# Four-layer transformer encoder, routed expert layers and a rotary attention block

A Trainium2 kernel in raw Bass, and a series of changes to it. Each change is traced through the code, then its result is given.

The kernel runs eight jobs of 512 rows through four encoder layers, a round of routed experts, a rotary attention pass and a second round of experts. The Pool engine scatters normalised rows into `x_rows` by indirect DMA, the tensor, scalar and vector engines run 23 tiles for each of two groups, and the sync engine loads weights and rows and stores results to `y_rows`. Pool's `gather` then brings expert rows into one of the two halves of `yg`, which share storage with `fp_sb` and `xnR`, and the vector engine's `combine` adds them, weighted, into `xs`. Every engine walks the same static schedule, `iterations` for attention and `tiles_and_steps` for the experts, and counting semaphores such as `y_gathered` and `combined` order the engines.

## The inputs

The reference program's inputs, by name, type and shape:

~~~text
L0_attn_a_x: float32 [8, 512, 128]
L0_attn_a_in_proj_w: float32 [4, 384, 128]
L0_attn_a_in_proj_b: float32 [4, 384]
L0_attn_a_out_proj_w: float32 [4, 128, 128]
L0_attn_a_out_proj_b: float32 [4, 128]
L0_attn_a_ffn1_w: float32 [4, 512, 128]
L0_attn_a_ffn1_b: float32 [4, 512]
L0_attn_a_ffn2_w: float32 [4, 128, 512]
L0_attn_a_ffn2_b: float32 [4, 128]
L0_attn_a_ln1_w: float32 [4, 128]
L0_attn_a_ln1_b: float32 [4, 128]
L0_attn_a_ln2_w: float32 [4, 128]
L0_attn_a_ln2_b: float32 [4, 128]
L0_attn_a_final_w: float32 [128]
L0_attn_a_final_b: float32 [128]
L0_attn_b_W_q: float32 [128, 128]
L0_attn_b_W_k: float32 [128, 128]
L0_attn_b_W_v: float32 [128, 128]
L0_attn_b_W_o: float32 [128, 128]
L0_ffn_centroids: float32 [8, 128]
L0_ffn_Wp: float32 [128, 128]
L0_ffn_bp: float32 [128]
L0_ffn_W1: float32 [8, 128, 512]
L0_ffn_b1: float32 [8, 512]
L0_ffn_W2: float32 [8, 512, 128]
L0_ffn_b2: float32 [8, 128]
~~~

## The kernel

This version passes the check below. Parts that the changes do not touch are left out, as marked.

~~~python
import math
from contextlib import ExitStack
import numpy as np
import concourse.bass as bass
from concourse import mybir
F32 = mybir.dt.float32
BF16 = mybir.dt.bfloat16
ALU = mybir.AluOpType
ACT = mybir.ActivationFunctionType
AX = mybir.AxisListType
P = 128
D = 128
T = 512
TT = T // P
JOBS = 8
H, HD = 16, 8
LAYERS = 4
FT = 4
E = 8
EPS = 1e-5
NEG = -3.0e38
SHIFT = 24.0
N_CONST = 19
ONES_PAIR = float(np.array([0x3F803F80], np.uint32).view(np.float32)[0])
NPART = 3
ROW_ALIBI = NPART * NPART * HD
N_ALIBI = 12
ROW_MAX = 96
ROWS = ROW_MAX + NPART
LOADS = 2 * NPART
PAIRS = H // 2
QUADS = H // 4
CPP = 5
CHUNKS = PAIRS * CPP
CPQ = 2 * CPP
HCOLS = 1536
PCOLS = 1280
SKEW = 2 * CPP
AP_QKV, AP_BV, AP_COL, AP_N = 0, 384, 512, 516
FP_W1, FP_W2, FP_B2, FP_WO, FP_BO, FP_COL, FP_N = 0, 512, 1024, 1152, 1280, 1408, 1414
BP_N = 6 * D
MP_C, MP_WP, MP_BP, MP_B1, MP_N = 0, 8, 136, 137, 137 + 32
GROUPS = 2
GS = JOBS // GROUPS
TILE = 256
CAP = GS * T
TILES = (2 * CAP + E * (TILE - 1)) // TILE
SPARE_TILES = TILES - 2 * CAP // TILE
GROWS = E * CAP + SPARE_TILES * TILE
STEPS = 13
CLEAR = N_ALIBI * H * T // D
CLEARS = -(-GROUPS * GROWS // CLEAR)
def _plain(eng):
    eng.get_value_cache().nocache = True
def hybrid_kernel(nc, x, apack, fpack, final, bpack, mpack, b2e, w1e, w2e,
                  alibi, rope, out, part_scr):
    ctx = ExitStack()
    with ctx:
        def sb(name, shape, dt=F32):
            return ctx.enter_context(nc.sbuf_tensor(name, shape, dt))
        def sem(name):
            return ctx.enter_context(nc.semaphore(name))
# ... lines 63 to 86 left out
        QS = [sb(f"QS{i}", [P, H, T], BF16) for i in range(2)]
        KS = [sb(f"KS{i}", [P, H, T], BF16) for i in range(2)]
        V = [sb(f"V{i}", [P, TT, H, HD + 1]) for i in range(4)]
# ... lines 90 to 107 left out
        OT = sb("OT", [P, QUADS, T])
# ... lines 109 to 115 left out
        R = sb("R", [P, TT, E + 1])
# ... lines 117 to 125 left out
        iota_e = sb("iota_e", [P, TT, E])
        row0 = sb("row0", [P, GROUPS, TT, E])
        iota_m = sb("iota_m", [P, E, E])
        iota_t = sb("iota_t", [P, TILES])
# ... lines 130 to 136 left out
        tab = sb("tab", [P, 4, TILES])
        table = [sb(f"table{n}", [P, 2, TILES], mybir.dt.int32) for n in range(GROUPS)]
        yg = [fp_sb[:, 0:2 * T].rearrange("p (k d) -> p k d", k=2 * TT), xnR[:].rearrange("p n t d -> p (n t) d")]
        x_rows = nc.dram_tensor("x_rows", [GROUPS * GROWS, D], F32, kind="Internal").ap()
        y_rows = nc.dram_tensor("y_rows", [GROUPS * GROWS, D], F32, kind="Internal").ap()
        bank = [ctx.enter_context(nc.psum_tensor(f"bank{i}", [P, T], F32)) for i in range(8)]
# ... lines 143 to 215 left out
        combine_step = sem("combine_step")
        combined = sem("combined")
        rln_step = sem("rln_step")
        rrstd_ready = sem("rrstd_ready")
# ... lines 220 to 245 left out
            def __init__(self, eng, s, n, each):
                self.eng, self.s, self.base, self.each, self.k = eng, s, n * each, each, 0
# ... lines 248 to 253 left out
            def end(self):
                assert self.k == self.each, (self.k, self.each)
        def tiles(buf, J):
            if isinstance(J, int):
                return buf[:, J * TT:(J + 1) * TT, :]
            return buf[:, bass.ds(J * TT, TT), :]
        def tile1(buf, J, t):
            if isinstance(J, int):
                return buf[:, J * TT + t, :]
            return buf[:, bass.ds(J * TT + t, 1), :].rearrange("p a d -> p (a d)")
        A_CHUNKS = [[(0, 0, 3)], [(0, 0, 2), (0, 384, 0)], [(1, 0, 3)], [(1, 0, 2), (1, 384, 0)],
                    [(0, 0, 1), (1, 256, 1)]]
        B_CHUNKS = [[(0, 0, 0)], [(0, 0, 1), (0, 384, 3)], [(1, 0, 0)], [(1, 0, 1), (1, 384, 3)],
                    [(0, 0, 2), (1, 256, 2)]]
        KT_COL = [0, 512, 1024, 896]
        def iteration(b, i, jobs, job_a, job_b, extras, tail):
            for pos in range(CHUNKS):
# ... lines 271 to 276 left out
                if 0 <= i < jobs and job_b:
                    job_b(b, i, pos)
                for what, rel, at in extras:
                    if at == (pos, 1) and 0 <= i + rel < jobs:
                        what(b, i + rel)
                if tail:
                    tail_steps((i - jobs) * CHUNKS + pos, tail)
        def tail_steps(n, route):
            for m in range(GS):
                k, off = divmod(n - TAIL_START - m * STREAM_GAP, STEP_GAP)
                if off == 0 and 0 <= k < STEPS:
                    route(m, k)
        TAIL_START, STREAM_GAP, STEP_GAP = -50, 18, 2
        def iterations(eng, base, jobs, job_a, job_b, extras, tail):
            for i in range(-2, jobs + 1):
                iteration(base, i, jobs, job_a, job_b, extras, tail)
        ROPE_EACH = 4
        ENC = LAYERS * JOBS
        def ln_init(j):
            return [0, 2, 4, 5, 7, 8, 10, 11][j]
        def ln_index(b, j):
            if isinstance(b, int):
                if b == ENC:
                    return LN_B + j
                if j < 4:
                    return [1, 3, 6, 9][j]
            return b + j + JOBS
        LN_B = JOBS + ENC
        XT_B = ENC
        def tiles_and_steps(gg, tile, route, finish=None):
            for i in range(TILES):
                for half_tile in range(2):
                    tile(gg, i, half_tile)
                    if gg % GROUPS == 0:
                        for m in range(GS):
                            k = 2 * i + half_tile - m * 9
                            if 0 <= k < STEPS:
                                route(GS + m, k)
                    elif finish and half_tile and i >= 8 and i % 4 == 0:
                        finish(i // 4 - 2)
        @block.tensor
        def _(pe):
            mm = nc.tensor.matmul
            def transposes(rows_ready, n, made):
                pe.wait_ge(rows_ready, n + 1)
                for t in range(TT):
                    last = nc.tensor.transpose(bankF[:, t * P:(t + 1) * P], xn[:, t, :], ident[:])
                last.then_inc(made, 1)
            def route(round_, m, k):
                S = round_ * JOBS + m
                gg, first = S // GS, S % GS == 0
                if k == 3:
                    pe.wait_ge(rxn_ready, S + 1)
                    if S % JOBS == 0:
                        pe.wait_ge(a_used, CHUNKS * (ENC + round_ * JOBS))
                    else:
                        pe.wait_ge(slots_ready, S)
                    if first and S > 0:
                        pe.wait_ge(table_ready, gg)
                    for t in range(TT):
                        last = nc.tensor.transpose(bankT[:, t * P:(t + 1) * P], xnR[:, S % 2, t, :], ident[:])
                    last.then_inc(rxt_made, 1)
                if k == 5:
                    pe.wait_ge(rxnT_ready, S + 1)
                    mm(bankT[:], mp_sb[:, MP_WP:MP_WP + D], xnT2[:], start=True, stop=True).then_inc(xp_ready, 1)
                if k == 7:
                    pe.wait_ge(cproj_ready, 1)
                    pe.wait_ge(xpT_ready, 2 * (S + 1))
                    for t in range(TT):
                        mm(bankT[:, t * 16:t * 16 + E], xpT[:, t * P:(t + 1) * P], cproj[:], start=True, stop=True)
                        last = mm(bankT[:, t * 16 + E:t * 16 + E + 1], sqT[:, t * P:(t + 1) * P], ones[:, 0:1],
                                  start=True, stop=True)
                    last.then_inc(r_ready, 1)
                if k == 10:
                    pe.wait_ge(sel_ready, S + 1)
                    ranks = bankT[:, 0:TT * E].rearrange("p (t e) -> p t e", t=TT)
                    mm(ranks, lower_b[:], sel_b[:], start=True, stop=False)
                    for d in range(1, TT):
                        last = mm(ranks[:, d:TT, :], ones_b[:], sel_b[:, 0:TT - d, :], start=False,
                                  stop=(first and d == TT - 1))
                    if not first:
                        for t in range(TT):
                            last = mm(ranks[:, t, :], ones_b[:], selsum_b[:], start=False, stop=(t == TT - 1))
                    last.then_inc(rank_made, 1)
                if k == 12 and S % GS == GS - 1:
                    pe.wait_ge(slots_ready, S + 1)
                    mm(bankT[:, 0:E], ones_b[:], selsum_b[:], start=True, stop=True).then_inc(count_made, 1)
            def attention(base, jobs, rope_job):
                def xt(b, j):
                    if j >= 2:
                        pe.wait_ge(mT_ready, b + j - 1)
                    elif j == 1:
                        pe.wait_ge(v_ready, b + 1)
                    transposes(xn_ready, ln_index(b, j), xt_ready)
# ... lines 371 to 394 left out
                def pass_a(b, j, c):
# ... lines 396 to 398 left out
                    if c == 0:
                        if j > 0:
                            pe.wait_ge(a_used, CHUNKS * (b + j))
                    elif j > 0 or c >= 3:
                        pe.wait_ge(a_used, CHUNKS * (b + j) + c - 2)
                    Q, K, bk = QS[j % 2], KS[j % 2], bankA[c % 3]
# ... lines 405 to 446 left out
                def attn_transposes(b, j):
                    pe.wait_ge(norm_done, TT * (b + j + 1))
                    for t in range(TT):
                        last = nc.tensor.transpose(bankR[:, t * P:(t + 1) * P], attn[:, t, :], ident[:])
                    last.then_inc(attnT_made, 1)
# ... lines 452 to 469 left out
                def ffn_xt(b, j):
                    transposes(fxn_ready, b + j, fxt_ready)
# ... lines 472 to 501 left out
                if not rope_job:
                    extras += [(ffn_xt, -1, (24, 1))]
                    extras += [(lambda b, j, ft=ft: ffn_up(b, j, ft), -1, ((26, 27, 27, 29)[ft], 1)) for ft in range(FT)]
                    extras += [(lambda b, j, t=t: ffn_down(b, j, t), -1, (35 + t, 1)) for t in range(TT)]
                iterations(pe, base, jobs, pass_a, pass_b, extras, lambda m, k: route(1 if rope_job else 0, m, k))
            def rows_to_columns(gg, i):
                n = gg * TILES + i
# ... lines 509 to 514 left out
            def down(n):
# ... lines 516 to 522 left out
                last.then_inc(ey_ready, 1)
            def expert_tile(gg, i, half_tile):
                n = gg * TILES + i
                if half_tile:
                    if i >= 1:
                        down(n - 1)
# ... lines 529 to 539 left out
                if i + 1 < TILES:
                    rows_to_columns(gg, i + 1)
            def experts(round_):
                for g in range(GROUPS):
                    tiles_and_steps(round_ * GROUPS + g, expert_tile, lambda m, k: route(round_, m, k))
            pe.wait_ge(const_done, N_CONST)
            pe.wait_ge(pv_clear, 1)
# ... lines 547 to 551 left out
            experts(0)
            pe.wait_ge(ey_added, GROUPS * TILES)
            pe.wait_ge(table_ready, GROUPS)
            attention(ENC, JOBS, True)
            pe.wait_ge(x_added, 2 * (ENC + JOBS) - 1)
            experts(1)
        @block.scalar
        def _(act):
            A = nc.scalar.activation
            def route(round_, m, k):
                S = round_ * JOBS + m
                if k == 4:
                    act.wait_ge(rxt_made, S + 1)
                    A(xnT2[:], bankT[:], ACT.Copy).then_inc(rxnT_ready, 1)
                if k == 6:
                    act.wait_ge(xp_ready, S + 1)
                    if m == 0:
                        act.wait_ge(p3_ready, 2 * (ENC + round_ * JOBS))
                    A(xpT, bankT[:], ACT.Identity, bias=mp_sb[:, MP_BP:MP_BP + 1]).then_inc(xpT_ready, 1)
                    A(sqT, bankT[:], ACT.Square, bias=mp_sb[:, MP_BP:MP_BP + 1]).then_inc(xpT_ready, 1)
            def attention(base, jobs, rope_job):
# ... lines 573 to 608 left out
                def evac_ot(b, j, g):
                    act.wait_ge(pv_done, QUADS * (b + j) + g + 1)
                    if g == 0 and j > 0:
                        act.wait_ge(otT_ready, TT * (b + j))
                    A(OT[:, g, :], bankPV[:], ACT.Copy).then_inc(ot_done, 1)
                def evac_attn(b, j):
                    act.wait_ge(attnT_made, b + j + 1)
                    A(attnT[:], bankR[:], ACT.Copy).then_inc(attnT_ready, 1)
# ... lines 617 to 622 left out
                def ffn_x(b, j):
                    act.wait_ge(fxt_ready, b + j + 1)
                    A(xnT[:], bankF[:], ACT.Identity, bias=fp_sb[:, FP_COL + 1:FP_COL + 2],
                      scale=fp_sb[:, FP_COL:FP_COL + 1]).then_inc(fxnT_ready, 1)
# ... lines 627 to 633 left out
                if not rope_job:
                    extras += [(ffn_x, -1, (25, 1)), (ffn_gelu, -1, (27, 1))]
                iterations(act, base, jobs, None, exps, extras, lambda m, k: route(1 if rope_job else 0, m, k))
            act.wait_ge(const_done, N_CONST)
            act.wait_ge(load_const, 16 * 3)
            attention(0, ENC, False)
            def columns(n):
                act.wait_ge(ex_ready, n + 1)
                A(xcols[n % 2], bankX[:, 0:TILE], ACT.Copy).then_inc(exT_ready, 1)
            def expert_tile(gg, i, half_tile):
                n = gg * TILES + i
                if half_tile:
                    if i + 1 < TILES:
                        columns(n + 1)
# ... lines 648 to 652 left out
                for ft in range(FT):
                    if ft % 2 == 0:
                        act.wait_ge(eh_ready, FT * n + ft + 2)
                    A(hT[n % 2][:, ft, :], bankH[n % 2][ft // 2][:, (ft % 2) * TILE:(ft % 2 + 1) * TILE], ACT.Gelu,
                      bias=B1[n % 3][:, ft:ft + 1]).then_inc(egelu_done, 1)
            def experts(round_):
                for g in range(GROUPS):
                    tiles_and_steps(round_ * GROUPS + g, expert_tile, lambda m, k: route(round_, m, k))
            experts(0)
            for n in range(3):
                act.wait_ge(y_stored[n], 16 * len(range(n, GROUPS * TILES, 3)))
            attention(ENC, JOBS, True)
            experts(1)
        @block.vector
        def _(dve):
            v = nc.vector
            def ln_stats(n, J, steps=ln_step):
                ch = Chain(dve, steps, n, 3)
                for t in range(TT):
                    last = v.bn_stats(stats[:, t, :], tile1(xs, J, t))
                ch.link(last)
                v.tensor_copy(spare[:, 0:1], half[:, 0:1])
                for t in range(TT):
                    last = v.bn_aggr(mv[:, t, :], stats[:, t, :])
                ch.link(last)
                ch.link(v.tensor_scalar(veps[:], mv[:, :, 1], EPS, None, ALU.add), wait=False)
                ch.end()
# ... lines 680 to 688 left out
                for t in range(TT):
                    last = v.bn_stats(rstats[:, t, :], xs[:, M * TT + t, :])
                ch.link(last)
                for t in range(TT):
                    last = v.bn_aggr(rmv[:, t, :], rstats[:, t, :])
                ch.link(last)
                ch.link(v.tensor_scalar(rveps[:], rmv[:, :, 1], EPS, None, ALU.add), wait=False)
                ch.end()
            def final_apply(M):
                rows = xs[:, M * TT:(M + 1) * TT, :]
                ch = Chain(dve, rfin_step, M, 4)
                dve.wait_ge(rrstd_ready, 2 * M + 1)
                for t in range(TT):
                    row = xs[:, M * TT + t, :]
                    last = v.tensor_scalar(row, row, rmv[:, t, 0:1], rrstd[:, t:t + 1], ALU.subtract, ALU.mult)
                ch.link(last)
                fw = fin_sb[:, 0:D].unsqueeze(1).broadcast_to([P, TT, D])
                fb = fin_sb[:, D:2 * D].unsqueeze(1).broadcast_to([P, TT, D])
                ch.link(v.tensor_tensor(rows, rows, fw, ALU.mult))
                ch.link(v.tensor_tensor(rows, rows, fb, ALU.add))
                dve.wait_ge(xr_loaded[M % 2], 16 * (M // 2 + 1))
                ch.link(v.tensor_tensor(rows, rows, xload[:, M % 2, :, :], ALU.add))
                ch.end()
            def expert_apply(S, n):
                M = S % JOBS
                dve.wait_ge(rrstd_ready, n + 1)
                if S >= 2:
                    dve.wait_ge(x_scattered[S % 2], 16 * 2 * TT * (S // 2))
                if S >= JOBS and M < 2:
                    dve.wait_ge(combined, JOBS)
                for t in range(TT):
                    last = v.tensor_scalar(xnR[:, S % 2, t, :], xs[:, M * TT + t, :], rmv[:, t, 0:1], rrstd[:, t:t + 1],
                                           ALU.subtract, ALU.mult)
                last.then_inc(rxn_ready, 1)
            n2, nrm, sc, xn2, omx, mn, t1_, t2_, ra, rb, i1, i2 = (s4[:, i, :] for i in range(12))
            dot, t1, a, ap1, ss, root, oh1, oh2, den, pick = (s8[:, i, :, :] for i in range(10))
            def b8(x):
                return x.unsqueeze(2).broadcast_to([P, TT, E])
            def row8(x):
                return x.unsqueeze(1).broadcast_to([P, TT, E])
            def distances(S):
                ch = Chain(dve, route_step, S, 18)
                dve.wait_ge(r_ready, S + 1)
                ch.link(v.tensor_copy(R[:], bankT[:, 0:64].rearrange("p (t c) -> p t c", t=TT)[:, :, 0:E + 1]))
                ch.link(v.tensor_copy(n2, R[:, :, E]), wait=False)
                dve.wait_ge(route_pow, 2 * S + 1)
                ch.link(v.tensor_scalar(nrm, nrm, 1e-7, None, ALU.max))
                ch.link(v.reciprocal(sc, nrm))
                ch.link(v.tensor_scalar(sc, sc, 0.95, 1.0, ALU.mult, ALU.min))
                ch.link(v.tensor_tensor(xn2, n2, sc, ALU.mult))
                ch.link(v.tensor_tensor(xn2, xn2, sc, ALU.mult))
                ch.link(v.tensor_scalar(xn2, xn2, 0.99, None, ALU.min))
                v.tensor_scalar(omx, xn2, -1.0, 1.0, ALU.mult, ALU.add)
                ch.link(v.tensor_tensor(dot, R[:, :, 0:E], b8(sc), ALU.mult))
                ch.link(v.scalar_tensor_tensor(out=t1, in0=dot, scalar=-2.0, in1=row8(cn[:, 2, :]),
                                               op0=ALU.mult, op1=ALU.add))
                ch.link(v.tensor_tensor(t1, t1, b8(xn2), ALU.add))
                ch.link(v.tensor_tensor(den, b8(omx), row8(cn[:, 1, :]), ALU.mult))
                ch.link(v.tensor_scalar(den, den, 1e-7, None, ALU.add))
# ... lines 748 to 782 left out
            def places(S):
                M, gg, first = S % JOBS, S // GS, S % GS == 0
                ch = Chain(dve, slot_step, S, 5)
                dve.wait_ge(rank_made, S + 1)
                ch.link(v.tensor_tensor(pick, bankT[:, 0:TT * E].rearrange("p (t e) -> p t e", t=TT),
                                        row0[:, gg % GROUPS, :, :], ALU.add))
                v.tensor_tensor(t1, pick, oh1, ALU.mult)
                ch.link(v.tensor_tensor(den, pick, oh2, ALU.mult))
# ... lines 791 to 802 left out
            def tile_table(gg):
                g = gg % GROUPS
                ch = Chain(dve, table_step, gg, 12)
                cnt, nt, st = tab[:, 0, 0:E], tab[:, 1, 0:E], tab[:, 2, 0:E + 1]
# ... lines 807 to 829 left out
            def route(round_, m, k):
                S = round_ * JOBS + m
                if k == 0:
                    if round_ == 0:
                        dve.wait_ge(f_added, 2 * (ENC - JOBS + m + 1))
                        route_stats(2 * m, m)
                    else:
                        dve.wait_ge(x_added, 2 * (ENC + m + 1))
                        route_stats(2 * JOBS + m, m)
                if k == 1 and round_ == 0:
                    final_apply(m)
                    route_stats(2 * m + 1, m)
                if k == 2:
                    expert_apply(S, 2 * m + 1 if round_ == 0 else 2 * JOBS + m)
                if k == 8:
                    distances(S)
                if k == 9:
                    nearest(S)
                if k == 11:
                    places(S)
                    if S % GS == GS - 1:
                        tile_table(S // GS)
            def combine(S):
                M = S % JOBS
                dve.wait_ge(y_gathered[S % 2], 16 * 2 * TT * (S // 2 + 1))
                for k in range(2):
                    for t in range(TT):
                        row = xs[:, M * TT + t, :]
                        last = v.scalar_tensor_tensor(out=row, in0=yg[S % 2][:, k * TT + t, :],
                                                      scalar=wts[:, M, k, t:t + 1], in1=row,
                                                      op0=ALU.mult, op1=ALU.add)
                    if k == 0:
                        last.then_inc(combine_step, 1)
                        dve.wait_ge(combine_step, S + 1)
                last.then_inc(combined, 1)
            def rope_ln():
                ln_stats(ln_index(ENC, 0), 0)
                dve.wait_ge(xt_ready, XT_B)
                dve.wait_ge(fxt_ready, ENC)
                ln_apply(ln_index(ENC, 0), 0)
            def first_layernorms():
                dve.wait_ge(x_loaded[0], 16)
                ln_stats(ln_init(0), 0)
                ln_apply(ln_init(0), 0, in_place=True)
                dve.wait_ge(xn_ready, ln_init(0) + 1)
                ln_stats(ln_index(0, 0), 0)
                ln_apply(ln_index(0, 0), 0)
            def attention(base, jobs, rope_job):
                def stream(b, j):
                    if isinstance(b, int):
                        return j % JOBS
                    return (b + j) & (JOBS - 1)
                def lns(b, j):
                    if rope_job:
                        dve.wait_ge(combined, j + 1)
                    ln_stats(ln_index(b, j), stream(b, j))
                def lna(b, j):
                    if j >= 1:
                        dve.wait_ge(xt_ready, (XT_B if rope_job else b) + j)
                    if j >= 4 and not rope_job:
                        dve.wait_ge(fxt_ready, b + j - 3)
                    ln_apply(ln_index(b, j), stream(b, j))
                def first_ln(b, j, n):
                    k = 2 * j + n
                    if isinstance(b, int) and 0 < k < JOBS:
                        dve.wait_ge(x_loaded[1], 16)
                        ln_stats(ln_init(k), k)
                        ln_apply(ln_init(k), k, in_place=True)
                        dve.wait_ge(xn_ready, ln_init(k) + 1)
                def split1(b, j, k):
                    dve.wait_ge(qk_ready, 2 * (b + j) + k + 1)
                    if j >= 1:
                        dve.wait_ge(parts_stored, 32 * (b + j))
                    v.tensor_copy(parts[:, k, 0, :], qk[:, k, :]).then_inc(p1_ready, 1)
                def split2(b, j, k):
                    dve.wait_ge(r1_ready, 2 * (b + j) + k + 1)
                    v.tensor_copy(parts[:, k, 1, :], resid[:, k, :]).then_inc(p2_ready, 1)
                def rotate(b, j, n):
                    k = n // 2
                    if j == 0 and n == 0:
                        dve.wait_ge(rope_loaded, 16)
                    dve.wait_ge(rproj_ready, ROPE_EACH * j + n + 1)
                    if n % 2 == 0:
                        if k == 0 and j >= 1:
# ... lines 914 to 960 left out
                def evac_max(b, j):
                    dve.wait_ge(mT_made, b + j + 1)
                    if j >= 1:
                        dve.wait_ge(m_loaded, 48 * (b + j))
                    v.tensor_copy(mT[:], mT_ps[0:NPART * H, :]).then_inc(mT_ready, 1)
# ... lines 966 to 986 left out
                def ffn_lns(b, j):
                    dve.wait_ge(x_added, 2 * (b + j + 1))
                    ln_stats(b + j, stream(b, j), fln_step)
                def ffn_lna(b, j):
                    ln_apply(b + j, stream(b, j), frstd_ready, fxn_ready)
# ... lines 992 to 1001 left out
                    extras += [(lambda b, j, n=n: rotate(b, j, n), 2, (4 + 2 * n, 1)) for n in range(4)]
                    extras += [(lambda b, j: split2(b, j, 0), 2, (11, 1)), (take_v, 2, (13, 1)),
                               (lambda b, j: split2(b, j, 1), 2, (15, 1))]
                else:
                    extras += [(lambda b, j: split1(b, j, 0), 2, (6, 1)), (lambda b, j: split1(b, j, 1), 2, (9, 1)),
                               (lambda b, j: split2(b, j, 0), 2, (9, 1)), (take_v, 2, (11, 1)),
                               (lambda b, j: split2(b, j, 1), 2, (12, 1))]
                extras += [(lambda b, j, t=t: normalise(b, j, t), -1, (8 + 2 * t, 0)) for t in range(TT)]
                extras += [(add_x, -1, (18, 1)), (negate_split, 1, (29, 1)), (evac_max, 1, (31 if rope_job else 34, 1)),
                           (lns, 3, (33, 1)), (lna, 3, (36, 1))]
                if not rope_job:
                    extras += [(ffn_lns, -1, (19, 1)), (ffn_lna, -1, (21, 1)), (ffn_add, -1, (39, 1))]
                    extras += [(lambda b, j, n=n: first_ln(b, j, n), 2, (17 + 8 * n, 1)) for n in range(2)]
                if rope_job:
                    extras += [(lambda b, j: combine(j) if j >= GS else None, 3, (31, 1))]
                iterations(dve, base, jobs, maxima, None, extras, lambda m, k: route(1 if rope_job else 0, m, k))
            def add_bias(n):
                dve.wait_ge(ey_ready, n + 1)
                if n >= 3:
                    dve.wait_ge(y_stored[n % 3], 16 * (n // 3))
                v.tensor_tensor(yrows[n % 3], bankY[n % 2][:, 0:2 * D].rearrange("p (h d) -> p h d", h=2),
                                B2[n % 3].unsqueeze(1).broadcast_to([P, 2, D]), ALU.add).then_inc(ey_added, 1)
            def expert_tile(gg, i, half_tile):
                if half_tile and i >= 1:
                    add_bias(gg * TILES + i - 1)
                if half_tile and i == TILES - 1:
                    add_bias(gg * TILES + i)
            def experts(round_):
                for g in range(GROUPS):
                    tiles_and_steps(round_ * GROUPS + g, expert_tile, lambda m, k: route(round_, m, k),
                                    lambda m: combine(round_ * JOBS + m))
                if round_ == 0:
                    rope_ln()
                else:
                    for m in range(GS, JOBS):
                        combine(JOBS + m)
            v.memset(bankPV[:], 0.0).then_inc(pv_clear, 1)
            dve.wait_ge(const_done, 2)
            first_layernorms()
            dve.wait_ge(const_done, N_CONST)
            dve.wait_ge(load_const, 16 * 3)
            n = [0]
            def step(ins):
                n[0] += 1
                ins.then_inc(cproj_step, 1)
                dve.wait_ge(cproj_step, n[0])
            c = mp_sb[:, MP_C:MP_C + E]
            v.tensor_tensor(cn[:, 0, :], c, c, ALU.mult).then_inc(c_step, 1)
            dve.wait_ge(c_made, 1)
            ch = Chain(dve, c_step, 0, 4)
            ch.k = 1
            ch.link(v.tensor_copy(cn[:, 2, :], bankR[:, 0:E]), wait=False)
            dve.wait_ge(cproj_pow, 1)
            step(v.tensor_scalar(cn[:, 1, :], cn[:, 1, :], 1e-7, None, ALU.max))
            step(v.reciprocal(cn[:, 1, :], cn[:, 1, :]))
            step(v.tensor_scalar(cn[:, 1, :], cn[:, 1, :], 0.95, 1.0, ALU.mult, ALU.min))
            step(v.tensor_tensor(cproj[:], c, cn[:, 1, :], ALU.mult))
            step(v.tensor_tensor(cn[:, 2, :], cn[:, 2, :], cn[:, 1, :], ALU.mult))
            step(v.tensor_tensor(cn[:, 2, :], cn[:, 2, :], cn[:, 1, :], ALU.mult))
            step(v.tensor_scalar(cn[:, 2, :], cn[:, 2, :], 0.99, None, ALU.min))
# ... lines 1062 to 1071 left out
        def _(pool):
            g = nc.gpsimd
            def rsqrt(n, steps=ln_step, done=rstd_ready):
                pool.wait_ge(steps, 3 * n + 3)
                g.tensor_tensor(rstd[:], veps[:], mhalf[:], ALU.pow).then_inc(done, 1)
# ... lines 1077 to 1116 left out
            def first_ln(b, j, n):
                k = 2 * j + n
                if isinstance(b, int) and 0 < k < JOBS:
                    rsqrt(ln_init(k))
            def route_rsqrt(n):
                pool.wait_ge(rln_step, 3 * n + 3)
                g.tensor_tensor(rrstd[:], rveps[:], mhalf[:], ALU.pow).then_inc(rrstd_ready, 1)
            def route(round_, m, k):
                S = round_ * JOBS + m
                if k == 0:
                    route_rsqrt(2 * m if round_ == 0 else 2 * JOBS + m)
                if k == 1 and round_ == 0:
                    route_rsqrt(2 * m + 1)
                if k == 8:
                    pool.wait_ge(route_step, 18 * S + 2)
                    g.tensor_tensor(s4[:, 1, :], s4[:, 0, :], half[:], ALU.pow).then_inc(route_pow, 1)
                    pool.wait_ge(route_step, 18 * S + 18)
                    g.tensor_tensor(s8[:, 5, :, :], s8[:, 4, :, :],
                                    half[:].unsqueeze(2).broadcast_to([P, TT, E]), ALU.pow).then_inc(route_pow, 1)
                if k == 11:
                    if S == 0:
                        pool.wait_ge(x_cleared, 16 * 2 * CLEARS)
                    pool.wait_ge(slots_ready, S + 1)
                    for c in range(2 * TT):
                        g.indirect_dma_start(
                            out=x_rows, out_offset=bass.IndirectOffsetOnAxis(ap=slots[:, m, c:c + 1], axis=0),
                            in_=xnR[:, S % 2, c % TT, :], in_offset=None).then_inc(x_scattered[S % 2], 16)
            def gather(S):
                m, gg = S % JOBS, S // GS
                if S % GS == 0:
                    for n in range(3):
                        pool.wait_ge(y_stored[n], 16 * len(range(n, TILES * (gg + 1), 3)))
                if S >= 2:
                    pool.wait_ge(combined, S - 1)
                if S % 2 == 1:
                    pool.wait_ge(x_scattered[0], 16 * TT * JOBS * (S // JOBS + 1))
                    pool.wait_ge(x_scattered[1], 16 * TT * JOBS * (S // JOBS + 1))
                elif S < 2:
                    pool.wait_ge(y_ready, ENC)
                for c in range(2 * TT):
                    g.indirect_dma_start(
                        out=yg[S % 2][:, c, :], out_offset=None, in_=y_rows,
                        in_offset=bass.IndirectOffsetOnAxis(ap=slots[:, m, c:c + 1], axis=0)).then_inc(y_gathered[S % 2], 16)
            def attention(base, jobs, rope_job):
                def split(b, j, k):
                    n = 2 * (b + j) + k
                    pool.wait_ge(p1_ready, n + 1)
                    g.tensor_tensor(resid[:, k, :], qk[:, k, :], parts[:, k, 0, :], ALU.subtract).then_inc(r1_ready, 1)
                def split3(b, j, k):
                    n = 2 * (b + j) + k
                    pool.wait_ge(p2_ready, n + 1)
                    g.tensor_tensor(parts[:, k, 2, :], resid[:, k, :], parts[:, k, 1, :],
                                    ALU.subtract).then_inc(p3_ready, 1)
                def clear_future(b, j, pair):
                    pool.wait_ge(exp_done, CHUNKS * (b + j) + CPP * (pair + 1))
                    h0 = 2 * (pair % 2)
                    rows = Pq[(pair // 2) % 2][:, h0:h0 + 2, :]
                    for n, blocks in ((6, rows.rearrange("p h (n c) -> p (h n) c", c=T)[:, :, 0:P]),
                                      (2, rows[:, :, KT_COL[3]:KT_COL[3] + P])):
                        g.affine_select(out=blocks, in_=blocks, compare_op=ALU.is_ge, fill=0.0, base=0,
                                        pattern=[[0, n], [1, P]],
                                        channel_multiplier=-1).then_inc(future_cleared, 1)
                extras = [(lambda b, j, pair=pair: clear_future(b, j, pair), 0, (CPP * (pair + 1) - 1, 1))
                          for pair in range(PAIRS)]
                extras += [(lambda b, j: split(b, j, 0), 2, (5, 1)), (lambda b, j: split(b, j, 1), 2, (8, 1)),
                          (lambda b, j: split3(b, j, 0), 2, (10, 1)), (lambda b, j: split3(b, j, 1), 2, (13, 1)),
                          (lambda b, j: rsqrt(ln_index(b, j)), 3, (34, 1))]
                def second_stack(b, j):
                    if isinstance(b, int) and b + j == 0:
                        pool.wait_ge(p3_ready, 2)
                        init_stack(1)
                if not rope_job:
                    extras += [(second_stack, 2, (14, 1))]
                    extras += [(lambda b, j: rsqrt(b + j, fln_step, frstd_ready), -1, (20, 1))]
                    extras += [(lambda b, j, n=n: first_ln(b, j, n), 2, (17 + 8 * n, 1)) for n in range(2)]
                else:
                    rsqrt(ln_index(base, 0))
                    extras += [(lambda b, j: gather(j) if j >= GS else None, 3, (20, 1))]
                iterations(pool, base, jobs, None, None, extras, lambda m, k: route(1 if rope_job else 0, m, k))
            def expert_tile(gg, i, half_tile):
                pass
            def experts(round_):
                for g in range(GROUPS):
                    tiles_and_steps(round_ * GROUPS + g, expert_tile, lambda m, k: route(round_, m, k),
                                    lambda m: gather(round_ * JOBS + m))
                if round_ == 1:
                    for m in range(GS, JOBS):
                        gather(JOBS + m)
            rsqrt(ln_index(0, 0))
            pool.wait_ge(c_step, 2)
            g.tensor_tensor(cn[:, 1, :], cn[:, 2, :], half[:, 0:1].broadcast_to([P, E]),
                            ALU.pow).then_inc(cproj_pow, 1)
            pool.wait_ge(rstd_ready, 2)
            pool.wait_ge(cproj_pow, 1)
            init_stack(0)
            attention(0, ENC, False)
            pool.wait_ge(x_added, 2 * ENC)
            for i in range(2):
                g.dma_start(QS[i][ROW_ALIBI:ROW_ALIBI + N_ALIBI, :, :], alibi[2]).then_inc(alibi_cleared, 16)
            experts(0)
            attention(ENC, JOBS, True)
            experts(1)
        @block.sync
        def _(sp):
            xv = x.rearrange("b (t p) d -> p (b t) d", p=P)
            ov = out.rearrange("b (t p) d -> p (b t) d", p=P)
            sp.dma_start(xs[:, 0:TT, :], xv[:, 0:TT, :]).then_inc(x_loaded[0], 16)
            for dst, src in ((ap_sb, apack[0]), (fp_sb, fpack[0])):
                sp.dma_start(dst[:], src).then_inc(apack_loaded if dst is ap_sb else fpack_loaded, 16)
            for dst, src in ((fin_sb, final), (bp_sb, bpack), (mp_sb, mpack)):
                sp.dma_start(dst[:], src).then_inc(load_const, 16)
            sp.dma_start(xs[:, TT:, :], xv[:, TT:, :]).then_inc(x_loaded[1], 16)
            def attention(base, jobs, rope_job, tail):
                def layer(b, j):
                    return (b + j) // JOBS if isinstance(b, int) else ((b + j) >> 3) & (LAYERS - 1)
                def load_front(b, j):
                    if j % 4 == 0:
                        sp.wait_ge(v_ready, b + j)
                        src = apack[bass.ds(layer(b, j), 1)].rearrange("a p n -> p (a n)")
                        sp.dma_start(ap_sb[:], src).then_inc(apack_loaded, 16)
# ... lines 1237 to 1269 left out
                def clear_rows(b, j):
                    for n in range(max(2 * (j - 1), 0), min(2 * j, CLEARS)):
                        r0 = n * CLEAR
                        w = min(CLEAR, GROUPS * GROWS - r0)
                        for rows in (x_rows, y_rows):
                            sp.dma_start(rows[r0:r0 + w, :].rearrange("(r k) d -> r (k d)", k=T // D),
                                         alibi[2].rearrange("a h t -> (a h) t")[0:w * D // T, :]).then_inc(x_cleared, 16)
# ... lines 1277 to 1289 left out
            def load_tile(gg, i):
                n = gg * TILES + i
                if n >= 3:
                    sp.wait_ge(ey_added, n - 2)
                e = sp.value_load(table[gg % GROUPS][0:1, 0, i:i + 1], min_val=0, max_val=E - 1)
                r = sp.value_load(table[gg % GROUPS][0:1, 1, i:i + 1], min_val=0, max_val=GROUPS * GROWS - TILE)
                k = n % 3
                for dst, src in ((W1[k], w1v[:, bass.ds(e, 1), :].rearrange("p a f -> p (a f)")),
# ... lines 1298 to 1303 left out
            def store_tile(gg, i, r):
                n = gg * TILES + i
                sp.wait_ge(ey_added, n + 1)
                sp.dma_start(y_rows[bass.ds(r, TILE), :].rearrange("(h p) d -> p h d", p=P),
                             yrows[n % 3]).then_inc(y_stored[n % 3], 16)
            def experts(round_):
                for g in range(GROUPS):
                    gg = round_ * GROUPS + g
                    sp.wait_ge(table_ready, gg + 1)
                    for n in range(2):
                        sp.wait_ge(x_scattered[n], 16 * TT * GS * (gg + 1))
                    at = {}
                    def expert_tile(gg, i, half_tile):
                        if half_tile:
                            return
                        at[i] = load_tile(gg, i)
                        if i >= 2:
                            store_tile(gg, i - 2, at[i - 2])
                    tiles_and_steps(gg, expert_tile, residual if round_ == 0 else lambda m, k: None)
                    for i in range(TILES - 2, TILES):
                        store_tile(gg, i, at[i])
# ... lines 1325 to 1332 left out
            for j in range(JOBS):
                sp.wait_ge(combined, JOBS + j + 1)
                sp.dma_start(ov[:, j * TT:(j + 1) * TT, :], xs[:, j * TT:(j + 1) * TT, :]).then_inc(stored, 16)
            sp.wait_ge(stored, 16 * JOBS)
def kernel(**inputs):
# ... lines 1338 to 1343 left out
    def rep(v):
        return np.broadcast_to(v[..., None, :], (*v.shape[:-1], P, v.shape[-1]))
# ... lines 1346 to 1365 left out
    def part(v):
        return (v.view(np.uint32) & np.uint32(0xFFFF0000)).view(f)
# ... lines 1368 to 1384 left out
    C, S = cos[dim // 2], sin[dim // 2] * np.where(dim % 2 == 0, -1, 1)[:, None].astype(f)
# ... lines 1386 to 1391 left out
    args = [nc.dram_tensor(k, v.shape, F32, kind="ExternalInput").ap() for k, v in arrays.items()]
    out = nc.dram_tensor("out_x", [JOBS, T, D], F32, kind="ExternalOutput").ap()
    part_scr = nc.dram_tensor("part_scr", [2, 2, NPART, P, T], BF16, kind="Internal").ap()
# ... lines 1395 to 1398 left out
~~~

## The check

Each version is built for the chip and then run in the instruction-level simulator with its race detector on. The run must end, and the outputs must be finite and agree with the reference within bounds. A version can fail by a data race (a PSUM bank conflict among them), a semaphore race, a deadlock, NaN or inf, wrong values, a read of memory that it has not written, or a refusal by the build. The simulator fills memory that was never written with NaN and refuses most reads of bytes that still belong to an earlier tile.

## Change 1, to the kernel above

This one passes the check and is taken as given; some later changes start from it.

~~~diff
--- before.py
+++ after.py
@@ -1197,8 +1197,10 @@
                 pass
             def experts(round_):
                 for g in range(GROUPS):
-                    tiles_and_steps(round_ * GROUPS + g, expert_tile, lambda m, k: route(round_, m, k),
-                                    lambda m: gather(round_ * JOBS + m))
+                    tiles_and_steps(round_ * GROUPS + g, expert_tile, lambda m, k: route(round_, m, k))
+                    if g == 1:
+                        for m in range(GS):
+                            gather(round_ * JOBS + m)
                 if round_ == 1:
                     for m in range(GS, JOBS):
                         gather(JOBS + m)
~~~

## Change 2, on top of change 1

~~~diff
--- before.py
+++ after.py
@@ -303,7 +303,7 @@
             return b + j + JOBS
         LN_B = JOBS + ENC
         XT_B = ENC
-        def tiles_and_steps(gg, tile, route, finish=None):
+        def tiles_and_steps(gg, tile, route):
             for i in range(TILES):
                 for half_tile in range(2):
                     tile(gg, i, half_tile)
@@ -312,8 +312,6 @@
                             k = 2 * i + half_tile - m * 9
                             if 0 <= k < STEPS:
                                 route(GS + m, k)
-                    elif finish and half_tile and i >= 8 and i % 4 == 0:
-                        finish(i // 4 - 2)
         @block.tensor
         def _(pe):
             mm = nc.tensor.matmul
@@ -715,7 +713,7 @@
                 if S >= 2:
                     dve.wait_ge(x_scattered[S % 2], 16 * 2 * TT * (S // 2))
                 if S >= JOBS and M < 2:
-                    dve.wait_ge(combined, JOBS)
+                    dve.wait_ge(combined, S)
                 for t in range(TT):
                     last = v.tensor_scalar(xnR[:, S % 2, t, :], xs[:, M * TT + t, :], rmv[:, t, 0:1], rrstd[:, t:t + 1],
                                            ALU.subtract, ALU.mult)
@@ -1028,8 +1026,10 @@
                     add_bias(gg * TILES + i)
             def experts(round_):
                 for g in range(GROUPS):
-                    tiles_and_steps(round_ * GROUPS + g, expert_tile, lambda m, k: route(round_, m, k),
-                                    lambda m: combine(round_ * JOBS + m))
+                    tiles_and_steps(round_ * GROUPS + g, expert_tile, lambda m, k: route(round_, m, k))
+                    if g == 1:
+                        for m in range(GS):
+                            combine(round_ * JOBS + m)
                 if round_ == 0:
                     rope_ln()
                 else:
~~~

The change drops `finish` from `tiles_and_steps`, runs the vector engine's first `GS` `combine` calls after the second group's tiles, and makes `expert_apply` wait for `combined` to reach `S`. Two things are to be checked: whether `gather` and the later `combine` calls can always advance each other, and whether every `combine` counted by `expert_apply`'s wait comes before that wait in the vector queue.

`gather(S)` from S = 2 on awaits `combined` of `S - 1`, while `combine(S)` awaits the `y_gathered` count that its own gather completes. Gathers 0 and 1 need no combine, so combine 0 releases gather 2, combine 1 releases gather 3, and so on. The `add_bias` calls now ahead of the loop wait on `ey_ready` and `y_stored`, which no later gather raises. This pair advances.

`expert_apply` runs at `k == 2` of `route`, and the rope attention calls `route(1, m, k)` from `tail_steps`. For m = 1, n is -50 + 18 + 4 = -28: iteration 7, position 12. There S = 9 and M = 1, so the vector engine awaits `combined` of 9. Only S = 0 to 3 in `experts(0)` and S = 4 to 7 in the rope attention lie ahead: eight increments.

The ninth is `combine(8)`, issued in `experts(1)` behind this wait. The Trainium skill's PSUM page gives the vector queue as strict FIFO, so it never issues. `rxn_ready` gets no increment for S = 9, and the tensor engine stops at `pe.wait_ge(rxn_ready, S + 1)`. This is a deadlock.

Verdict: it deadlocks.

Result: the version deadlocked.

~~~text
DeadlockException: Deadlock detected!
simulate(): machine quiescent with 33 timeline(s) still parked — deadlock:
  core 0 I-18124: parked on SemWait { wait: SyncWait { sync_type: semaphore, id: 183, ant_name: Some("rxn_ready"), wait_mode: sem_ge_imm, wait_value: Some(10), wait_reg: None }, receive_overhead_ns: 12 }
  core 0 I-24262: parked on SemWait { wait: SyncWait { sync_type: semaphore, id: 147, ant_name: Some("b_ready"), wait_mode: sem_ge_imm, wait_value: Some(1576), wait_reg: None }, receive_overhead_ns: 8 }
  core 0 I-24264: parked on DeviceAcquire { device: Engine { engine: Activation, component: WAIT_STAGE }, role: OTHER, parts: DeviceParts { mask: 65535, mode: 0 } }
  core 0 I-24266: parked on DeviceAcquire { device: Engine { engine: Activation, component: WAIT_STAGE }, role: OTHER, parts: DeviceParts { mask: 65535, mode: 0 } }
[cut]
~~~

## Change 3, to the kernel above

~~~diff
--- before.py
+++ after.py
@@ -880,8 +880,6 @@
                         return j % JOBS
                     return (b + j) & (JOBS - 1)
                 def lns(b, j):
-                    if rope_job:
-                        dve.wait_ge(combined, j + 1)
                     ln_stats(ln_index(b, j), stream(b, j))
                 def lna(b, j):
                     if j >= 1:
~~~

The change removes from `lns` the wait on `combined` that preceded `ln_stats` in the rope attention. Two things are to be checked: whether the last writes of `combine` to `xs` for jobs from `GS` on are complete before `bn_stats` reads those rows, and whether the writes for the earlier jobs, combined in `experts(0)`, are ordered before their reads by some other wait.

For jobs from 4 on, the rope extras put `combine(j)` at position 31 and `lns` at position 33 of the same iteration. `combine(4)` awaits `combine_step` of 5, which covers its four writes with k = 0. The four writes with k = 1 follow, and the last raises `combined`. `ln_stats` then reads `tile1(xs, J, t)` with `bn_stats`, and its first `ch.link` comes only after those four reads. With `combined` no longer awaited, no printed wait orders the k = 1 write of job 4's first row before the `bn_stats` of that row.

Jobs 1 to 3 are combined in `experts(0)`. `combine(3)` awaits `combine_step` of 4, raised behind the writes of jobs 0 to 2. For job 3, `rope_ln` follows with `ln_stats`, whose links await vector instructions issued after `combine(3)`. Those jobs are ordered.

The Trainium skill's VectorE page measured a stale read between consecutive instructions and found one intervening op enough. At least three lie between each write and its read here, so that measurement predicts no stale read, but no wait orders the two, which the detector refuses: a data race on `xs`.

Verdict: it fails with a data race.

Result: the version failed with a data race.

~~~text
RaceCondition: Single-core race (core 0)
READ(xs) without proper synchronization with prior op WRITE(xs) which is DVE instruction #4186, but this READ is only synchronized with DVE instructions through #4185.
Prior Instruction I-32335 : DVE TensorScalarPtr wait:S[combine_step]>=5 out=[dt.float32@xs_set+2048:[[4096, 128], [1, 128]]] in=[dt.float32@fp_sb_set+512:[[1414, 128], [1, 128]], dt.float32@wts_set+36:[[64, 128], [1, 1]], dt.float32@xs_set+2048:[[4096, 128], [1, 128]]] op0=AluOpType.mult reverse0=False op1=AluOpType.add reverse1=False apply_transpose=False is_tensor_scalar_addr=False is_scalar_tensor_tensor=True is_tensor_tensor_scan=False negate_second_output=False 
Current Instruction I-32343 : DVE BNStats out=[dt.float32@stats_set:[[24, 128], [1, 6]]] in=[dt.float32@xs_set+2048:[[4096, 128], [1, 128]]] 
~~~

## Change 4, on top of change 1

~~~diff
--- before.py
+++ after.py
@@ -1028,8 +1028,10 @@
                     add_bias(gg * TILES + i)
             def experts(round_):
                 for g in range(GROUPS):
-                    tiles_and_steps(round_ * GROUPS + g, expert_tile, lambda m, k: route(round_, m, k),
-                                    lambda m: combine(round_ * JOBS + m))
+                    tiles_and_steps(round_ * GROUPS + g, expert_tile, lambda m, k: route(round_, m, k))
+                    if g == 1:
+                        for m in range(GS):
+                            combine(round_ * JOBS + m)
                 if round_ == 0:
                     rope_ln()
                 else:
@@ -1197,10 +1199,8 @@
                 pass
             def experts(round_):
                 for g in range(GROUPS):
-                    tiles_and_steps(round_ * GROUPS + g, expert_tile, lambda m, k: route(round_, m, k))
-                    if g == 1:
-                        for m in range(GS):
-                            gather(round_ * JOBS + m)
+                    tiles_and_steps(round_ * GROUPS + g, expert_tile, lambda m, k: route(round_, m, k),
+                                    lambda m: gather(round_ * JOBS + m))
                 if round_ == 1:
                     for m in range(GS, JOBS):
                         gather(JOBS + m)
~~~

Pool's first `GS` `gather` calls return to the `finish` argument, and the vector engine's matching `combine` calls move to a loop after the second group's tiles. Two things are to be checked: whether the second group's `add_bias` calls can all finish while Pool waits in `gather` on `combined`, and whether each half of `yg` keeps its gathered rows until the later `combine` has read them.

In the second group `add_bias` awaits `ey_ready` from the tensor engine and, from n = 3, `y_stored` from the sync engine's stores. The sync engine starts that group on `table_ready` of `gg + 1` and on `x_scattered` of `16 * TT * GS * (gg + 1)`, which is 512 for `gg` = 1. The scatters of S = 4 to 7 that complete this count precede every gather in Pool's queue. Pool has no tile work, so while it sits in `gather(2)` on `combined` of 1, all 23 `add_bias` calls can finish. `combine(0)` then runs on the rows of `gather(0)` and releases it.

`gather(S)` writes `yg[S % 2]`, last read by `combine(S - 2)`. Its wait `pool.wait_ge(combined, S - 1)` needs `S - 1` increments, which includes that combine, so rows 0 and 1 stay in place however late the loop starts. `yg[1]` is `xnR`: the `expert_apply` writes for S = 4 to 7 lie in the first group, and S = 8 and 9 await `combined` of 8. `rope_ln` reads job 0 only after the `combine_step` wait of `combine(3)`.

Verdict: it passes the check.

Result: the version passed the check.

## Change 5, on top of change 1

~~~diff
--- before.py
+++ after.py
@@ -312,8 +312,6 @@
                             k = 2 * i + half_tile - m * 9
                             if 0 <= k < STEPS:
                                 route(GS + m, k)
-                    elif finish and half_tile and i >= 8 and i % 4 == 0:
-                        finish(i // 4 - 2)
         @block.tensor
         def _(pe):
             mm = nc.tensor.matmul
~~~

The change deletes the branch of `tiles_and_steps` that calls `finish`, leaving Pool's `gather` loop after the second group and the vector engine's `combine` argument as they were. Two things are to be checked: whether the vector engine issues a `combine` for each of the first `GS` jobs of a round, and whether `combined` reaches the count that each `gather` with `S >= 2` awaits.

The vector engine hands `combine` to `tiles_and_steps` as `finish`, and the deleted lines were the only call of it. Its second group now holds `add_bias` calls alone, followed in round 0 by `rope_ln`. No combine is issued for S = 0 to 3; the first on the vector queue is that of job 4 in the rope attention.

Pool still runs gathers 0 to 3 in its loop. Gathers 0 and 1 need no `combined`, but `gather(2)` awaits 1 and the count is 0, so Pool stops. Behind it lies `rsqrt(ln_index(base, 0))`, the first instruction of Pool's rope attention, which raises `rstd_ready` for the layernorm in `rope_ln`. The vector engine's `ln_apply` there lacks `rstd` and cannot proceed, so `xn_ready` gets no increment for index `LN_B` = 40. The tensor engine's `xt` for job 0 stays in `transposes`, `xt_ready` does not rise, and the vector queue never reaches job 4's combine. The circle is closed.

`lns` for job 1 would also lack its `combined` of 2, but it is queued behind `rope_ln`.

Verdict: it deadlocks.

Result: the version deadlocked.

~~~text
DeadlockException: Deadlock detected!
simulate(): machine quiescent with 56 timeline(s) still parked — deadlock:
  core 0 I-15032: parked on DeviceAcquire { device: Engine { engine: PE, component: WAIT_STAGE }, role: OTHER, parts: DeviceParts { mask: 65535, mode: 0 } }
  core 0 I-15032: parked on SemWait { wait: SyncWait { sync_type: semaphore, id: 122, ant_name: Some("xn_ready"), wait_mode: sem_ge_imm, wait_value: Some(41), wait_reg: None }, receive_overhead_ns: 29 }
  core 0 I-15033: parked on DeviceAcquire { device: Engine { engine: PE, component: WAIT_STAGE }, role: OTHER, parts: DeviceParts { mask: 65535, mode: 0 } }
  core 0 I-15034: parked on DeviceAcquire { device: Engine { engine: PE, component: WAIT_STAGE }, role: OTHER, parts: DeviceParts { mask: 65535, mode: 0 } }
[cut]
~~~
